# A change to a kernel

A Trainium2 kernel in raw Bass. Each change is traced through the code before it is run; then its result is given, and at the end why.

## The inputs

The reference program's inputs, by name, type and shape:

~~~text
x: float32 [8, 128, 256]
ctx_2048: float32 [8, 128, 256]
mask_Bx1x2048_fk1: float32 [8, 1, 256]
mask_BxS2_bk0: bool [8, 128]
L0_xattn_Wq: float32 [128, 128]
L0_xattn_bq: float32 [128]
L0_xattn_Wk: float32 [128, 128]
L0_xattn_bk: float32 [128]
L0_xattn_Wv: float32 [128, 128]
L0_xattn_bv: float32 [128]
L0_ffn_gate_w: float32 [256, 8]
L0_ffn_gate_b: float32 [8]
L0_ffn_w1: float32 [8, 256, 1024]
L0_ffn_b1: float32 [8, 1024]
L0_ffn_w2: float32 [8, 1024, 256]
L0_ffn_b2: float32 [8, 256]
L1_xattn_context_lens: int32 [1]
L1_xattn_Wq: float32 [256, 256]
L1_xattn_bq: float32 [256]
L1_xattn_gq: float32 [256]
L1_xattn_Wk: float32 [256, 256]
L1_xattn_bk: float32 [256]
L1_xattn_gk: float32 [256]
L1_xattn_Wv: float32 [256, 256]
L1_xattn_bv: float32 [256]
L1_xattn_Wk_img: float32 [256, 256]
L1_xattn_bk_img: float32 [256]
L1_xattn_gk_img: float32 [256]
L1_xattn_Wv_img: float32 [256, 256]
L1_xattn_bv_img: float32 [256]
L1_xattn_Wo: float32 [256, 256]
L1_xattn_bo: float32 [256]
L1_ffn_W1: float32 [1024, 256]
L1_ffn_b1: float32 [1024]
L1_ffn_W2: float32 [256, 1024]
L1_ffn_b2: float32 [256]
L1_ffn_s_act1: float32 [1]
L1_ffn_s_act2: float32 [1]
L2_xattn_Wq: float32 [256, 2048]
L2_xattn_Wk: float32 [256, 2048]
L2_xattn_Wv: float32 [256, 2048]
L2_xattn_Wo: float32 [2048, 256]
L2_ffn_W: float32 [256, 256]
L2_ffn_b: float32 [256]
L2_ffn_lora_A: float32 [8, 16, 256]
L2_ffn_lora_B: float32 [8, 256, 16]
L2_ffn_gate_w: float32 [8, 256]
L2_ffn_gate_b: float32 [8]
L3_ffn_attn_norm_w: float32 [256]
L3_ffn_q_w: float32 [2048, 256]
L3_ffn_k_w: float32 [512, 256]
L3_ffn_v_w: float32 [512, 256]
L3_ffn_o_w: float32 [256, 2048]
L3_ffn_q_norm_w: float32 [128]
L3_ffn_k_norm_w: float32 [128]
L3_ffn_ffn_norm_w: float32 [256]
L3_ffn_gate_w: float32 [8, 256]
L3_ffn_wg: float32 [8, 176, 256]
L3_ffn_wu: float32 [8, 176, 256]
L3_ffn_wd: float32 [8, 256, 176]
~~~

## The kernel

This version passes the check below. Parts that the changes do not touch are left out, as marked.

~~~python
from contextlib import ExitStack
import numpy as np
import concourse.bass as bass
from concourse import mybir
F32 = mybir.dt.float32
BF16 = mybir.dt.bfloat16
U8 = mybir.dt.uint8
U32 = mybir.dt.uint32
I32 = mybir.dt.int32
ALU = mybir.AluOpType
ACT = mybir.ActivationFunctionType
AX = mybir.AxisListType
B, T, D = 8, 128, 256
NT = B * T
KD = D // 128
# ... lines 16 to 42 left out
def rows(ap, n=128):
    return ap.broadcast_to([n, ap.shape[-1]])
def build(nc, x, ctx, ctxT, mask, maskT, kvmask, a_wqT, a_wkT, a_wvT, a_bq, a_bk, a_bv, a_sel,
# ... lines 46 to 50 left out
    with ex:
        def sb(name, shape, dt=F32):
            return ex.enter_context(nc.sbuf_tensor(name, shape, dt))
        def sem(name):
            return ex.enter_context(nc.semaphore(name))
        P = ex.enter_context(nc.psum_tensor("P", [128, 8, 512], F32))
# ... lines 57 to 60 left out
        CT = sb("CT", [128, KD, NT + T])
# ... lines 62 to 74 left out
        ld_x, ld_c, ld_id = sem("ld_x"), sem("ld_c"), sem("ld_id")
        cst_p, cst_v = sem("cst_p"), sem("cst_v")
        ln_st, ln_mv, ln_ve, ln_rs, xn_ready = map(
            sem, ("ln_st", "ln_mv", "ln_ve", "ln_rs", "xn_ready"))
        tb_pe, tb_ev = sem("tb_pe"), sem("tb_ev")
        g_step, g_exp = sem("g_step"), sem("g_exp")
# ... lines 81 to 100 left out
        def transposes_pe(pe, s, src):
            for b in range(B):
                pe.wait_ge(xn_ready, B * s + b + 1)
                if B * (s - 1) + b >= 2:
                    pe.wait_ge(tb_ev, B * (s - 1) + b - 1)
# ... lines 106 to 109 left out
        def transposes_act(act, s):
            for b in range(B):
                act.wait_ge(tb_pe, B * (s - 1) + b + 1)
                act.activation(XNT[:, :, b * T:b * T + T],
                               P[:, b % 2, 0:256].rearrange("p (k t) -> p k t", k=KD),
                               ACT.Copy).then_inc(tb_ev, 1)
# ... lines 116 to 148 left out
        (a_ld, a_msk, a_exs, a_exd, a_one, a_zero, a_qk, a_qkf, a_p, a_parts, a_scr, a_p1, a_max, a_m, a_x,
         a_mp, a_mt, a_mtc, a_mrow, a_p2, a_e, a_pv, a_cc, a_v, a_vp, a_rt, a_rz, a_o, a_ot, a_tmq) = (
            sem("a_" + n) for n in ("ld msk exs exd one zero qk qkf p parts scr p1 max m x mp mt mtc mrow p2 e "
                                    "pv cc v vp rt rz o ot tmq").split())
        a_stk = [[sem(f"a_stk{p}{half}") for half in range(2)] for p in range(3)]
        LEAD = H + 8
        STEPS = B * H + LEAD + 16
        a_ldv, a_qb, a_ve, a_ab, a_free = map(sem, ("a_ldv", "a_qb", "a_ve", "a_ab", "a_free"))
        def s0_loads(sp):
# ... lines 158 to 162 left out
            for dst, src in ((wqT, a_wqT), (wkT, a_wkT), (bqk[:, 0:1], a_bq), (bqk[:, 1:2], a_bk),
                             (CX[:, 0:2, :], ctx_cbt[:, 0:2, :]), (TMf[:, 0:2 * D], rows(mask_row[:, 0:2 * D]))):
                sp.dma_start(dst, src).then_inc(a_ld, 16)
# ... lines 166 to 168 left out
            for dst, src in ((wvT, a_wvT), (bvb, rows(a_bv)), (tmT, maskT), (selm, a_sel),
                             (TMf[:, 2 * D:], rows(mask_row[:, 2 * D:]))):
                sp.dma_start(dst, src).then_inc(a_ldv, 16)
        def s0_extra(eng, n, half):
            p, h0 = n % 3, 8 * half
            for e, S in enumerate((QS, KS)):
                eng.dma_start(S[p][72:90, h0:h0 + 8, :], SCRE[n, e].rearrange("r (a t) -> r a t", a=1)
                              .broadcast_to([18, 8, D])).then_inc(a_stk[p][half], 16)
        def s0_stack(sp, n, half):
# ... lines 178 to 182 left out
            for i in range(3):
                q = SCR[n, i, 0].rearrange("(d h) t -> d (h t)", h=H)[:, cols]
                k = SCR[n, :, 1].rearrange("j (d h) t -> d j (h t)", h=H)[:, :, cols]
                sp.dma_start(QS[p][24 * i:24 * i + 24, h0:h0 + 8, :].rearrange("p h t -> p (h t)"),
                             q.rearrange("d (a n) -> d a n", a=1).broadcast_to([8, 3, 8 * D])).then_inc(done, 16)
# ... lines 188 to 210 left out
        def s0_pe(pe):
# ... lines 212 to 221 left out
            def values(n):
                if n == 0:
                    pe.wait_ge(a_ldv, 80)
                else:
                    pe.wait_ge(a_mtc, n)
                for c in range(2):
                    v = pe.matmul(P[:, 6, c * 128:c * 128 + 128], CX[:, n, c * 128:c * 128 + 128], wvT,
                                  start=True, stop=True)
                v.then_inc(a_v, 1)
# ... lines 231 to 239 left out
            def turned(n, h):
# ... lines 241 to 247 left out
                elif i >= DRAIN:
                    pe.wait_ge(a_max, H * B)
                elif i >= 2:
# ... lines 251 to 299 left out
            for step in range(STEPS):
# ... lines 301 to 308 left out
                if h == 6 and n < B:
                    values(n)
# ... lines 311 to 321 left out
        def s0_masks(dve):
# ... lines 323 to 335 left out
            for i in range(3):
                for w in range(2):
                    dve.tensor_copy(q9[:, w, i], expart[:, i, w:w + 1].broadcast_to([8, 3, D]))
                dve.tensor_copy(k9[:, 0, :, i], expart[:, i, 2:3].broadcast_to([8, 3, D])).then_inc(a_exs, 1)
# ... lines 340 to 349 left out
        def s0_dve(dve):
            def finish(m, h):
# ... lines 352 to 355 left out
                elif h == 3:
# ... lines 357 to 360 left out
                elif h == 4:
                    dve.wait_ge(a_o, m + 1)
                    dve.tensor_tensor(X[:, m, :], X[:, m, :], Ya, ALU.add).then_inc(a_x, 1)
                elif h == 5:
                    dve.wait_ge(a_x, m + 1)
                    dve.bn_stats(lstat[:, 0, :], X[:, m, :]).then_inc(ln_st, 1)
                elif h == 6:
                    dve.wait_ge(ln_st, call + 1)
                    dve.bn_aggr(lmv[:, 0, :], lstat[:, 0, :]).then_inc(ln_mv, 1)
                elif h == 7:
                    dve.wait_ge(ln_mv, call + 1)
                    dve.tensor_scalar(lve[:, 0, :], lmv[:, 0, 1:2], EPS_LN, None, ALU.add).then_inc(ln_ve, 1)
                elif h == 10:
# ... lines 374 to 410 left out
        def s0_act(act):
            def queries_keys(n):
# ... lines 413 to 417 left out
                act.activation(qkb[:, 0, :], P[:, 5, 0:D], ACT.Identity, bias=bqs, scale=float(8.0 ** -0.5))
                act.activation(qkb[:, 1, :], P[:, 5, D:2 * D], ACT.Identity, bias=bqk[:, 1:2]).then_inc(a_qb, 1)
            def values(n):
                act.wait_ge(a_v, n + 1)
                if n > 0:
                    act.wait_ge(a_vp, n)
                act.activation(Vt.rearrange("p c d -> p (c d)"), P[:, 6, 0:256], ACT.Copy).then_inc(a_ve, 1)
# ... lines 425 to 455 left out
            for step in range(STEPS):
# ... lines 457 to 469 left out
                if h == 7 and n < B:
                    values(n)
# ... lines 472 to 479 left out
        def s0_pool(pool):
            def split(n):
# ... lines 482 to 488 left out
                pool.tensor_tensor(qkf, qkb, TM[:, n:n + 1, :].broadcast_to([128, 2, D]), ALU.mult).then_inc(a_qkf, 1)
# ... lines 490 to 504 left out
            def values(n):
                pool.wait_ge(a_ve, n + 1)
                if n >= 2:
                    pool.wait_ge(a_pv, 4 * (n - 2) + 4)
                if n == 0:
                    pool.wait_ge(a_zero, 2)
                    pool.wait_ge(a_ldv, 80)
                pool.tensor_tensor(Vt, Vt, bvb.rearrange("p (a d) -> p a d", a=1).broadcast_to([128, 2, 128]),
                                   ALU.add).then_inc(a_cc, 1)
                pool.wait_ge(a_cc, n + 1)
                for c in range(2):
                    for ii in range(2):
                        to = VP[n % 2][:, c].rearrange("p (s a r) d -> p s a r d", s=2, a=2)
                        of = Vt[:, c, :].rearrange("p (s a r d) -> p s a r d", s=2, a=2, d=8)
                        t = pool.tensor_scalar(to[:, :, ii, :, 16 * ii:16 * ii + 8], of[:, :, ii, :, :],
                                               tmT[:, n, c:c + 1], None, ALU.mult)
                t.then_inc(a_vp, 1)
# ... lines 522 to 528 left out
            for n in range(B + 3):
# ... lines 530 to 540 left out
                if n < B:
                    values(n)
# ... lines 543 to 587 left out
        (b_ld, b_lg, b_lgT, b_lt, b_LG, b_cT, b_cTs, b_up, b_h, b_dn, b_acc) = (
            sem("b_" + n) for n in "ld lg lgT lt LG cT cTs up h dn acc".split())
        b_w = [sem("b_w0"), sem("b_w1"), sem("b_w2")]
# ... lines 591 to 596 left out
        def gates(dve, c, on_exp, with_all, chosen=None):
# ... lines 598 to 602 left out
            def over_e(v):
                return v.rearrange("p (b a) -> p b a", a=1).broadcast_to([128, B, NE])
# ... lines 605 to 608 left out
            mine = v.rearrange("p (b e a) -> p b e a", b=B, a=1).broadcast_to([128, B, NE, NE])
            other = (ge if on_exp else LG)
            o = other.rearrange("p b (a e) -> p b a e", a=1).broadcast_to([128, B, NE, NE])
# ... lines 612 to 614 left out
            step(dve.tensor_tensor(gt[1].rearrange("p (b e) f -> p b (e f)", b=B),
                                   gt[1].rearrange("p (b e) f -> p b (e f)", b=B),
                                   low.rearrange("p (a n) -> p a n", a=1).broadcast_to([128, B, NE * NE]), ALU.mult))
# ... lines 618 to 632 left out
        def logits_pe(pe, c, weights, loaded, pe_done, act_done, turned):
            pe.wait_ge(loaded[0], loaded[1])
            for t in range(2):
                pe.wait_ge(tb_ev, B * (c - 1) + 4 * t + 4)
# ... lines 637 to 648 left out
        def s1_sp0(sp):
            for dst, src in ((gw, b_gate.rearrange("(k p) e -> p k e", p=128)), (gbb, rows(b_gateb)),
                             (low, rows(lower)), (upperf, b_upper), (b2w, b_b2),
                             (CT[:, :, 0:NT], ctxT.rearrange("(k p) n -> p k n", p=128))):
                sp.dma_start(dst, src).then_inc(b_ld, 16)
# ... lines 654 to 696 left out
        def ranks_pe(pe, done):
            seen = sel.rearrange("p b e -> p (b e)")
            pe.matmul(P[:, 7, 0:B * NE], upper, seen, start=True, stop=False)
            for b in range(B - 1):
                pe.matmul(P[:, 7, NE * b + NE:B * NE].rearrange("p (b e) -> p b e", e=NE), ones_b,
                          sel[:, b:b + 1, :].broadcast_to([128, B - 1 - b, NE]), start=False, stop=(b == B - 2))
# ... lines 703 to 711 left out
        def s1_pe(pe):
# ... lines 713 to 721 left out
            def bias(b):
                at = (b % 2) * D
                pe.matmul(P[:, BIAS[b // 2], at:at + D], combT[:, b * T:b * T + T], b2w, start=True,
                          stop=True).then_inc(b_dn, 1)
            pe.wait_ge(b_cTs, 1)
            for b in range(4):
                bias(b)
# ... lines 729 to 731 left out
            for b in range(4, B):
                bias(b)
            def turn(j):
                pe.wait_ge(b_xg[j % 4], 16 * (j // 4) + 16)
                if j >= 2:
                    pe.wait_ge(b_xt, XT0 + j - 1)
                for k in range(KD):
                    m = pe.transpose(P[:, 4 + j % 2, k * 128:k * 128 + 128], xg[j % 4][:, k * 128:k * 128 + 128], idf[:, :])
                m.then_inc(b_tr, 1)
# ... lines 741 to 760 left out
            turn(0)
            turn(1)
            up(0)
            pe.wait_ge(b_acc, B)
            for j in range(NB):
                if j + 2 < NB:
                    turn(j + 2)
# ... lines 768 to 770 left out
        def s1_act(act):
# ... lines 772 to 778 left out
            for j in range(NB):
                for f in range(FC):
# ... lines 781 to 784 left out
                    act.activation(hT[j % 2][:, f, :], P[:, 2 * (j % 2) + f // 4, f % 4 * 128:f % 4 * 128 + 128],
                                   ACT.Gelu_apprx_tanh, bias=w1x[j % 3][:, 2 * F0 + f:2 * F0 + f + 1]).then_inc(b_h, 1)
        def route_dve(dve, pos, pos0, rank, rank0, loaded, at):
# ... lines 788 to 792 left out
            def over_b(v):
                return v.rearrange("p (b a) -> p b a", a=1).broadcast_to([128, B, NE])
            def over_e(v):
                return v.rearrange("p (a e) -> p a e", a=1).broadcast_to([v.shape[0], B, NE])
            def over_j(v):
                return v.rearrange("p (i a) -> p i a", a=1).broadcast_to([128, 2 * B, NB])
            dve.wait_ge(rank, rank0 + 1)
            dve.wait_ge(loaded, at)
            step(dve.tensor_tensor(nb8, P[:, 6, 0:NE].rearrange("p (e a) -> p e a", a=1).broadcast_to([128, NE, NE]),
# ... lines 802 to 809 left out
            dve.tensor_tensor(ends, nb[0:1].rearrange("p (a e) -> p a e", a=1).broadcast_to([1, NB, NE]),
                              blocks[0:1].rearrange("p (j a) -> p j a", a=1).broadcast_to([1, NB, NE]),
# ... lines 812 to 822 left out
            step(dve.tensor_tensor(inblock[:, :, 0, :], blocks.rearrange("p (a j) -> p a j", a=1)
                                   .broadcast_to([128, 2 * B, NB]), over_j(jAB.rearrange("p w b -> p (w b)")), ALU.is_equal))
            dve.tensor_scalar(inblock[:, :, 1, :], inblock[:, :, 0, :], part[:, 0:1], None, ALU.mult)
            dve.tensor_tensor(inblock[:, :, 2, :], inblock[:, :, 0, :], over_j(tile16), ALU.mult)
            step(dve.tensor_tensor(inlane, lanes.rearrange("p (a l) -> p a l", a=1).broadcast_to([128, 2 * B, 128]),
                                   lAB.rearrange("p w (b a) -> p (w b) a", a=1).broadcast_to([128, 2 * B, 128]),
# ... lines 829 to 843 left out
        def s1_dve(dve):
            dve.wait_ge(b_lt, 1)
            dve.wait_ge(b_ld, 96)
            dve.tensor_tensor(LG, P[:, 4, 0:B * NE].rearrange("p (b e) -> p b e", b=B),
                              gbb.rearrange("p (a e) -> p a e", a=1).broadcast_to([128, B, NE]), ALU.add).then_inc(b_LG, 1)
# ... lines 849 to 915 left out
        def before(n, k=1, j=None):
# ... lines 917 to 924 left out
        c_qT = [ar2.view([128, 4, T]) for _ in range(2)]
        c_kb = [ar2.view([128, KD, 4, T]) for _ in range(2)]
# ... lines 927 to 934 left out
        cw = ar3.view([128, KD, 3 * D])
# ... lines 936 to 938 left out
        hm = sm.view([128, 4])
        after = Arena(big3)
        after.at = ar3.at
# ... lines 942 to 948 left out
        d_b1c = sm.view([128, FC])
        d_bs = [sm.view([128, FC]) for _ in range(4)]
        d_sc = sm.view([128, 16])
        d_am = sm.view([128, 2])
        SCRM = nc.dram_tensor("scr_m", (128, 2), F32, kind="Internal").ap()
        (d_ld, d_st, d_q, d_up, d_h, d_hs, d_hq_, d_dn, d_yb, d_acc) = (
            sem("d_" + n) for n in "ld st q up h hs hq dn yb acc".split())
        c_m = [sm.view([128, 8]) for _ in range(2)]
        c_sst, c_vet, c_rst = (sm.view([128, 2, 2]) for _ in range(3))
# ... lines 958 to 963 stand in the diff
        for m in range(B):
            ORDER += [("attend", m + 2)] * (m + 2 < B) + [("feed", m)]
        LN23 = {what: i for i, what in enumerate(ORDER)}
        FED = 6
        TURNS23 = []
        TURNED = {}
        for k in range(B + 1):
            TURNS23 += [("attend", k - 1)] * (0 <= k - 1 < B) + [("feed", k - 3)] * (0 <= k - 3 < FED)
            TURNED[k] = 2 * B + len(TURNS23)
        TB23 = {what: 2 * B + i + 1 for i, what in enumerate(TURNS23)}
        FEED_BANK = [7] * FED + [6] * (B - FED)
        def s2_sp(sp):
            sp.wait_ge(xn_ready, 2 * B)
            for dst, src in ((cw, c_w.rearrange("(k p) n -> p k n", p=128)),
                             (cwo, c_wo.rearrange("(k p) n -> p k n", p=128)), (cbqk, rows(c_bqk)),
                             (cgqk, rows(c_gqk)), (cbv, rows(c_bv)), (cbo, rows(c_bo)), (hm, head16)):
                sp.dma_start(dst, src).then_inc(c_ld, 16)
            for dst, src in ((d_w1f, d_w1.rearrange("(k p) f -> p k f", p=128)),
                             (d_w2f, d_w2.rearrange("(f p) d -> p f d", p=128)), (d_b1c, d_b1), (d_b2b, rows(d_b2)),
                             (d_sc[:, 0:1], rows(d_s1)), (d_sc[:, 1:2], rows(d_s2))):
                sp.dma_start(dst, src).then_inc(d_ld, 16)
        D_READY = 43
        def prepare(dve, j):
# ... lines 987 to 1014 left out
            elif j == 3:
                step(dve.tensor_reduce(d_am[:, 1:2], w2, AX.X, ALU.max, apply_absolute_value=True), 2)
            elif j == 9:
# ... lines 1018 to 1025 left out
            elif j == 10:
                step(ts(w1, w1, d_sc[:, 4:5], 7.0, ALU.mult, ALU.min), 10)
            elif j == 11:
                step(ts(w1, w1, -8.0, ROUND, ALU.max, ALU.add), 11)
            elif j == 12:
                step(ts(q1, w1, ROUND, None, ALU.subtract), 12)
            elif j == 13:
                step(ts(w2, w2, d_sc[:, 5:6], 7.0, ALU.mult, ALU.min), 13)
            elif j == 14:
                step(ts(w2, w2, -8.0, ROUND, ALU.max, ALU.add), 14)
            elif j == 15:
                step(ts(q2, w2, ROUND, None, ALU.subtract), 15)
            elif j == 16:
                limit(d_b1c, d_sc[:, 10:11], b1a, 16)
            elif j == 17:
                rounded(b1a, b1r, b1m, 20)
            elif j == 18:
                signed(d_b1c, d_sc[:, 12:13], b1r, b1s, 25)
            elif j == 19:
                limit(d_b2b, d_sc[:, 11:12], b2a_, 30)
            elif j == 20:
                rounded(b2a_, b2r, b2m, 34)
            elif j == 21:
                signed(d_b2b, d_sc[:, 9:10], b2r, b2s, 39)
        QK_BANK, V_BANK = ([4 * (n == 1) + i for n in range(B)] for i in range(2))
        def s23_pe(pe):
            def project_context(n):
# ... lines 1053 to 1064 stand in the diff
                    t = pe.matmul(P[:, QK_BANK[n], 0:D], XNT[:, k, n * T:n * T + T], cw[:, k, 0:D], start=(k == 0),
                                  stop=(k == KD - 1))
                t.then_inc(c_pj, 1)
            def turn_routed(b):
                pe.wait_ge(xn_ready, 2 * B + b + 1)
                if b > 0:
                    pe.wait_ge(tb_ev, B + b)
                for k in range(KD):
                    t = pe.transpose(P[:, 7, k * T:k * T + T], XN[:, b, k * 128:k * 128 + 128], idf[:, :])
                t.then_inc(tb_pe, 1)
            def turn(n):
                pe.wait_ge(c_qkn, n + 1)
                for j in range(4):
                    t = pe.transpose(P[:, QK_BANK[n], j * T:j * T + T], c_qn[:, j // 2, j % 2 * 128:j % 2 * 128 + 128], idf[:, :])
                t.then_inc(c_tr, 1)
            def scores(h):
                n, c = divmod(h, 2)
                pe.wait_ge(c_qkT, n + 1)
                pe.wait_ge(c_kbd, h + 1)
                if h == 1:
                    pe.wait_ge(c_qkT, 2)
                    pe.wait_ge(c_v, 2)
# ... lines 1087 to 1089 left out
                for i in range(2):
                    half = slice(64 * i, 64 * i + 64)
                    t = pe.matmul(P[:, 2 + 2 * c + i, :], c_qT[n % 2][half, c, :], c_kb[n % 2][half, c], start=True,
                                  stop=True)
                t.then_inc(c_s, 1)
            def turn_probs(h):
                pe.wait_ge(c_exp, h + 1)
                for j in range(8):
                    t = pe.transpose(P[:, 2 + 2 * (h % 2) + j // 4, j % 4 * T:j % 4 * T + T], c_ex[h % 2][:, j, :],
                                     idf[:, :])
                t.then_inc(c_t, 1)
            def weigh(h):
                n, c = divmod(h, 2)
                pe.wait_ge(c_PT, h + 1)
                pe.wait_ge(c_PTv, h + 1)
                pe.wait_ge(c_v, n + 1)
                if c == 0 and n > 0:
                    pe.wait_ge(c_x, n)
                for what in range(2):
                    for i in range(2):
                        for r in range(4):
                            j = 2 * r + i
                            t = pe.matmul(P[32 * r:32 * r + 32, 6, c * D + what * T:c * D + what * T + T],
                                          c_one[:, i, :] if what else c_vp[n % 3][:, 8 * c + j, :],
                                          c_pt[h % 2][:, j, :], start=(i == 0), stop=(i == 1))
                t.then_inc(c_pv, 1)
            def output(n):
                pe.wait_ge(c_o, 2 * n + 2)
                for k in range(KD):
                    t = pe.matmul(P[:, 6, 0:D], c_OT[:, k, :], cwo[:, k, :], start=(k == 0), stop=(k == KD - 1))
                t.then_inc(c_y, 1)
            def turn_rows(k, bank):
                turns = [what for what in (("attend", k - 1), ("feed", k - 3)) if what in TB23]
# ... lines 1123 to 1129 stand in the diff
                    for j in range(KD):
                        t = pe.transpose(P[:, bank, i * D + j * T:i * D + j * T + T], XN[:, n, j * 128:j * 128 + 128],
                                         idf[:, :])
                    t.then_inc(tb_pe, 1)
            def up(n, i):
                if i == 0:
                    pe.wait_ge(d_q, 3 * n + 3)
                    if n == FED:
                        pe.wait_ge(c_x, B)
                    elif n > 0:
                        pe.wait_ge(d_yb, n)
                else:
                    pe.wait_ge(d_h, 2 * n + 1)
                for f in range(4):
                    for k in range(KD):
                        t = pe.matmul(P[:, FEED_BANK[n], f * T:f * T + T],
                                      d_w1q[:, k, 512 * i + 128 * f:512 * i + 128 * f + 128], d_xq[n % 2][:, k, :],
                                      start=(k == 0), stop=(k == KD - 1))
                t.then_inc(d_up, 1)
            def down(n):
                pe.wait_ge(d_hq_, 2 * n + 2)
                for f in range(FC):
# ... lines 1152 to 1159 stand in the diff
                if 0 <= w + 1 < HALVES:
                    scores(w + 1)
                if 0 <= w < HALVES:
                    turn_probs(w)
                if not odd:
                    if 0 <= k - 1 < B:
# ... lines 1166 to 1180 stand in the diff
                if 0 <= k - 2 < B:
                    up(k - 2, odd)
                if 0 <= w < HALVES:
                    weigh(w)
                if 1 <= w + 5 < B:
                    turn_routed(w + 5)
            return output, turn_rows, up, down
        def s23_act(act):
            def copy_probs(h):
                act.wait_ge(c_t, h + 1)
                if h >= 2:
                    act.wait_ge(c_pv, h - 1)
                act.activation(c_pt[h % 2][:, 0:4, :].rearrange("p j t -> p (j t)"), P[:, 2 + 2 * (h % 2), :],
                               ACT.Copy).then_inc(c_PT, 1)
            def exps(h):
# ... lines 1196 to 1198 left out
                for j in range(8):
                    t = act.activation(c_ex[h % 2][:, j, :], P[:, 2 + 2 * (h % 2) + j // 4, j % 4 * T:j % 4 * T + T],
                                       ACT.Exp, bias=c_m[h % 2][:, j:j + 1])
                t.then_inc(c_exp, 1)
            def squares(n):
                act.wait_ge(c_qkf, n + 1)
                if n > 0:
                    act.wait_ge(c_ss, n)
                if n >= 2:
                    act.wait_ge(c_ve, n - 1)
                for a in range(2):
                    t = act.activation(c_junk[:, a, :], c_qk[:, a, :], ACT.Square, accum_out=c_sst[:, n % 2, a:a + 1])
                t.then_inc(c_ss, 1)
            def copy_qk(n):
                act.wait_ge(c_tr, n + 1)
                if n >= 2:
                    act.wait_ge(c_s, 2 * n - 2)
                    act.wait_ge(c_kbd, 2 * n - 2)
                act.activation(c_qT[n % 2].rearrange("p j t -> p (j t)"), P[:, QK_BANK[n], :], ACT.Copy).then_inc(c_qkT, 1)
            def copy_rows(k, bank):
                act.wait_ge(tb_pe, TURNED[k])
                for i, (what, n) in enumerate((("attend", k - 1), ("feed", k - 3))):
                    if (what, n) in TB23:
                        act.activation(XNT[:, :, n * T:n * T + T],
                                       P[:, bank, i * D:i * D + D].rearrange("p (k t) -> p k t", k=KD),
                                       ACT.Copy).then_inc(tb_ev, 1)
            def relu(n, i):
# ... lines 1226 to 1228 left out
                for f in range(4):
                    t = act.activation(d_hf[:, 4 * i + f, :], P[:, FEED_BANK[n], f * T:f * T + T], ACT.Relu,
                                       bias=d_b1c[:, 4 * i + f:4 * i + f + 1], scale=d_sc[:, 12:13])
                t.then_inc(d_h, 1)
            def copy_routed(b):
                act.wait_ge(tb_pe, B + b + 1)
                act.activation(XNT[:, :, b * T:b * T + T], P[:, 7, 0:D].rearrange("p (k t) -> p k t", k=KD),
                               ACT.Copy).then_inc(tb_ev, 1)
            act.wait_ge(d_st, D_READY)
            copy_routed(0)
            for w in WINDOWS:
                k, odd = divmod(w, 2)
                if 0 <= w < HALVES:
                    copy_probs(w)
# ... lines 1243 to 1255 stand in the diff
                    copy_routed(w + 5)
            return copy_rows, relu
        def s23_dve(dve):
            def bias(n):
                dve.wait_ge(c_pj, n + 1)
                if n > 0:
                    dve.wait_ge(c_ss, n)
# ... lines 1263 to 1268 stand in the diff
                    pair = lambda v: v.rearrange("p (q i d) -> p q i d", i=2, d=16)[:, :, i, :]
                    t = dve.tensor_tensor(c_vp[n % 3].rearrange("p (q i) d -> p q i d", i=2)[:, :, i, 16 * i:16 * i + 16],
                                          pair(P[:, V_BANK[n], 0:D]), pair(cbv), ALU.add)
                t.then_inc(c_v, 1)
            def normalise(n):
                dve.wait_ge(c_rs, n + 1)
                dve.wait_ge(c_qkf, n + 1)
                if n > 0:
                    dve.wait_ge(c_tr, n)
                for a in range(2):
                    t = dve.scalar_tensor_tensor(out=c_qn[:, a, :], in0=c_qk[:, a, :], scalar=c_rst[:, n % 2, a:a + 1],
                                                 in1=cgqk[:, a * D:a * D + D], op0=ALU.mult, op1=ALU.mult)
                t.then_inc(c_qkn, 1)
            def maxima(h):
                dve.wait_ge(c_s, h + 1)
# ... lines 1284 to 1288 left out
            def copy_probs(h):
                dve.wait_ge(c_t, h + 1)
                if h >= 2:
                    dve.wait_ge(c_pv, h - 1)
                dve.tensor_copy(c_pt[h % 2][:, 4:8, :].rearrange("p j t -> p (j t)"),
                                P[:, 3 + 2 * (h % 2), :]).then_inc(c_PTv, 1)
            def divide(h):
# ... lines 1296 to 1301 left out
                dve.tensor_tensor(c_OT[:, c, :], P[:, 6, c * D:c * D + T], c_rzt[:, c, :], ALU.mult).then_inc(c_o, 1)
# ... lines 1303 to 1327 left out
                                         op1=ALU.add).then_inc(d_yb, 1)
                dve.wait_ge(d_yb, n + 1)
                dve.tensor_tensor(X[:, n, :], X[:, n, :], d_tmp, ALU.add).then_inc(d_acc, 1)
                moments("feed", n, (d_acc, n + 1))
            first_half(dve, 0)
            routed_row(dve, 0)
            routed_row(dve, 1)
            dve.wait_ge(c_ld, 112)
            dve.wait_ge(c_cb, 1)
            for w in WINDOWS:
# ... lines 1338 to 1349 stand in the diff
                    if 0 <= k - 3 < B:
                        feed(k - 3)
                    if 0 <= k - 1 < B:
# ... lines 1353 to 1364 stand in the diff
                        quantise(k - 2, 1)
                if 2 <= w + 6 < B:
                    routed_row(dve, w + 6)
            return add, quantise, feed, apply
        def s23_pool(pool):
            def rms(n):
                pool.wait_ge(c_ss, n + 1)
                if n >= 2:
                    pool.wait_ge(c_qkn, n - 1)
                pool.tensor_scalar(c_vet[:, n % 2, :], c_sst[:, n % 2, :], 1.0 / D, EPS_RMS, ALU.mult, ALU.add).then_inc(
# ... lines 1375 to 1388 stand in the diff
            def quantise(n):
                pool.wait_ge(tb_ev, TB23["attend", n])
                pool.tensor_scalar(d_xt, XNT[:, :, n * T:n * T + T], d_sc[:, 6:7], 7.0, ALU.mult, ALU.min).then_inc(d_q, 1)
                pool.wait_ge(d_q, 3 * n + 1)
                pool.tensor_scalar(d_xt, d_xt, -8.0, ROUND, ALU.max, ALU.add).then_inc(d_q, 1)
                pool.wait_ge(d_q, 3 * n + 2)
                if n >= 2:
                    pool.wait_ge(d_up, 2 * n - 2)
                pool.tensor_scalar(d_xq[n % 2], d_xt, ROUND, None, ALU.subtract).then_inc(d_q, 1)
            def routed(b):
# ... lines 1399 to 1405 left out
            pool.tensor_scalar(cgqk[:, 0:D], cgqk[:, 0:D], 0.25, None, ALU.mult).then_inc(c_cb, 1)
            pool.wait_ge(c_cb, 1)
            for i in range(2):
                pool.memset(c_one[:, i, 16 * i:16 * i + 16], 1.0)
            routed(0)
            routed(1)
            for w in WINDOWS:
                k, odd = divmod(w, 2)
                if odd and 2 <= w + 6 < B:
                    routed(w + 6)
# ... lines 1416 to 1434 stand in the diff
            for what in (("feed", B - 2), ("feed", B - 1)):
                ln_rsqrt(pool, LN_FIRST + 2 * B + LN23[what], LN23[what] % 2)
        e_wqk = big1[:, 0:8192].rearrange("p (g w k n) -> p g w k n", g=4, w=2, k=KD)
        e_wvs = big1[:, 8192:12288].rearrange("p (g k n) -> p g k n", g=4, k=KD)
        e_wos = big1[:, 12288:16384].rearrange("p (h d) -> p h d", h=H)
        fr2 = Arena(big2)
        def heads3(at):
            return big3[:, at:at + 512].rearrange("p (j t) -> p j t", j=4)
        e_q, e_k, e_pt, e_o = map(heads3, (2304, 2816, 5888, 6400))
# ... lines 1444 to 1446 left out
        (e_ld, e_s, e_qk, e_v, e_t, e_pv, e_y, e_qkT, e_exp, e_PT, e_max, e_bias, e_rz, e_pn, e_vs, e_oT, e_x) = (
            sem("e_" + n) for n in "ld s qk v t pv y qkT exp PT max bias rz pn vs oT x".split())
        SCALE = float(HD ** -0.5)
# ... lines 1450 to 1455 left out
        (f_ld, f_pj, f_one, f_x1, f_g, f_ex, f_c, f_t, f_T, f_y, f_x2) = (
            sem("f_" + n) for n in "ld pj one x1 g ex c t T y x2".split())
# ... lines 1458 to 1463 left out
        (m_ld, m_pre, m_sc, m_a, m_b, m_max, m_exp, m_rz, m_rv, m_pn, m_tr, m_T, m_y, m_x) = (
            sem("m_" + n) for n in "ld pre sc a b max exp rz rv pn tr T y x".split())
# ... lines 1466 to 1487 left out
        h_pq, h_pkv, h_qt, h_kt, h_s, h_t, h_pv, h_y, i_lg, i_lt, i_up, i_dn = pe_again = (
            a_qk, a_p1, a_p2, a_pv, a_v, a_mt, a_ot, c_pj, c_tr, c_s, c_t, c_pv)
        (h_tab, h_h2, h_r1, h_qrd, h_k1, h_k2, h_krd, h_vs, h_max, h_bias, h_rz, h_pn, h_oT, h_hid, h_x,
         i_LG, i_a, i_acc) = dve_again = (
            a_zero, a_one, a_max, a_m, a_x, a_mp, a_mtc, a_exs, a_free, a_rz, a_o, a_tmq, c_qkf, c_v, c_qkn,
# ... lines 1493 to 1497 left out
        h_ld, h_ld2, h_lt, i_ld, i_z = map(sem, ("h_ld", "h_ld2", "h_lt", "i_ld", "i_z"))
# ... lines 1499 to 1529 left out
        def s57_sp(sp):
            sp.wait_ge(xn_ready, 3 * B + LN23["attend", B - 1] + 1)
            for dst, src in ((f_ws, f_w.rearrange("(k p) n -> p k n", p=128)), (f_lbs, f_lb), (f_bs, rows(f_bias))):
                sp.dma_start(dst, src).then_inc(f_ld, 16)
            sp.dma_start(m_u8, rows(kvmask)).then_inc(m_ld, 16)
            sp.wait_ge(xn_ready, 5 * B)
            for dst, src in ((h_an, rows(h_norm)), (h_fn, rows(i_norm)), (h_qw, rows(h_qn)), (h_kw, rows(h_kn)),
                             (h_c, h_cos), (h_sn, h_sin), (h_ca, causal)):
                sp.dma_start(dst, src).then_inc(h_lt, 16)
# ... lines 1539 to 1541 left out
            for dst, src in ((h_wks, h_wk), (h_wvs, h_wv)):
                sp.dma_start(dst, src.rearrange("(k p) n -> p k n", p=128)).then_inc(h_ld, 16)
# ... lines 1544 to 1553 left out
        def s47_pe(pe, last_rows):
# ... lines 1555 to 1563 left out
            def keys4(m):
                b, g = divmod(m, 4)
                for j in range(4):
                    for k in range(KD):
                        t = pe.matmul(P[:, 1, j * T:j * T + T], e_wqk[:, g, 1, k, j * 128:j * 128 + 128],
                                      CT[:, k, b * T:b * T + T], start=(k == 0), stop=(k == KD - 1))
                t.then_inc(e_qk, 1)
            def values4(m):
# ... lines 1572 to 1574 left out
                for k in range(KD):
                    t = pe.matmul(P[:, 2, :], CT[:, k, b * T:b * T + T], e_wvs[:, g, k, :], start=(k == 0),
# ... lines 1577 to 1599 left out
            def output4(m):
                b, g = divmod(m, 4)
                pe.wait_ge(e_oT, m + 1)
                if m == 0:
                    pe.wait_ge(tb_ev, TURNED[B])
# ... lines 1605 to 1621 left out
            def second(G):
                if row_at(G, 5) is not None:
# ... lines 1624 to 1627 left out
                    else:
                        pe.wait_ge(tb_ev, 4 * B)
                    turn_rows("lora", b, XN[:, b, :])
                elif row_at(G, 7) is not None:
# ... lines 1632 to 1636 left out
                elif row_at(G, 8) is not None:
                    b = row_at(G, 8)
                    pe.wait_ge(xn_ready, XN_AT["lora", b])
                    pe.wait_ge(tb_ev, TB_AT["memory", b] - 1)
                    turn_rows("memory", b, XN[:, b, :])
                elif row_at(G, 10) is not None:
# ... lines 1643 to 1646 left out
            def third(G):
                if row_at(G, 5) is not None:
                    b = row_at(G, 5)
                    pe.wait_ge(tb_ev, TB_AT["lora", b])
# ... lines 1651 to 1656 left out
                elif row_at(G, 7) is not None:
# ... lines 1658 to 1660 left out
                elif row_at(G, 8) is not None:
                    b = row_at(G, 8)
                    pe.wait_ge(tb_ev, TB_AT["memory", b])
                    for k in range(KD):
                        t = pe.matmul(P[:, 6, 0:T], XNT[:, k, b * T:b * T + T], CT[:, k, b * T:b * T + T],
                                      start=(k == 0), stop=(k == KD - 1))
                    t.then_inc(m_sc, 1)
                elif row_at(G, 10) is not None:
# ... lines 1669 to 1671 left out
            def keys(b):
                if b > 0:
                    pe.wait_ge(h_vs, b)
                pe.wait_ge(tb_ev, TB_AT["grouped", b])
# ... lines 1676 to 1679 left out
            def values(b):
                pe.wait_ge(h_kT, b + 1)
                for k in range(KD):
                    t = pe.matmul(P[:, 1, :], XNT[:, k, b * T:b * T + T], h_wvs[:, k, :], start=(k == 0),
                                  stop=(k == KD - 1))
                t.then_inc(h_pkv, 1)
            def queries(m):
# ... lines 1687 to 1690 left out
                if g == 0:
                    pe.wait_ge(tb_ev, TB_AT["grouped", b])
# ... lines 1693 to 1696 left out
            def turn(bank, src, done):
                for j in range(4):
                    t = pe.transpose(P[:, bank, j * T:j * T + T], src[:, j, :], idf[:, :])
                t.then_inc(done, 1)
            def turn_keys(b):
                pe.wait_ge(h_krd, b + 1)
                turn(1, h_kr, h_kt)
            def turn_queries(m):
# ... lines 1705 to 1707 left out
                turn(3, h_qr[m % 2], h_qt)
# ... lines 1709 to 1720 left out
            def turn_probs(m):
# ... lines 1722 to 1724 left out
                turn(5, h_pr[m % 2], h_t)
# ... lines 1726 to 1750 left out
            pe.wait_ge(tb_ev, TURNED[B - 1])
# ... lines 1752 to 1760 left out
            for m in range(NM):
# ... lines 1762 to 1794 left out
                if m == LAST:
                    values(0)
# ... lines 1797 to 1808 left out
            for m in range(NM):
# ... lines 1810 to 1833 left out
                if b + 1 < B and g == 3:
                    values(b + 1)
# ... lines 1836 to 1838 left out
        def s47_act(act, last_rows):
# ... lines 1840 to 1846 left out
            def exps4(m):
# ... lines 1848 to 1850 left out
                for j in range(4):
                    t = act.activation(e_p[m % 2][:, j, :], P[:, 3 + m % 2, j * T:j * T + T], ACT.Exp,
                                       bias=e_bi[m % 2][:, j:j + 1], scale=SCALE, accum_out=e_z[m % 2][:, j:j + 1])
# ... lines 1854 to 1859 left out
            def copy_rows(what, b):
                act.wait_ge(tb_pe, TB_AT[what, b])
                act.activation(XNT[:, :, b * T:b * T + T], P[:, 6, 0:D].rearrange("p (k t) -> p k t", k=KD),
                               ACT.Copy).then_inc(tb_ev, 1)
            def exps_memory(G):
                if row_at(G, 9) is not None:
# ... lines 1866 to 1869 left out
                    act.activation(m_t, m_s, ACT.Exp, bias=m_mx, accum_out=m_z).then_inc(m_exp, 1)
# ... lines 1871 to 1883 left out
            def second(G):
                if row_at(G, 5) is not None:
                    copy_rows("lora", row_at(G, 5))
                elif row_at(G, 7) is not None:
# ... lines 1888 to 1892 left out
                elif row_at(G, 8) is not None:
                    copy_rows("memory", row_at(G, 8))
                elif row_at(G, 10) is not None:
# ... lines 1896 to 1900 left out
            def squares(bank, junk, out, done):
                for j in range(4):
                    t = act.activation(junk[:, j, :], P[:, bank, j * T:j * T + T], ACT.Square, accum_out=out[:, j:j + 1])
                t.then_inc(done, 1)
            def query_squares(m):
# ... lines 1906 to 1910 left out
                squares(0, h_jq, h_qs[:, m % 4, :], h_qss)
            def key_squares(b):
# ... lines 1913 to 1917 left out
                squares(1, h_jk, h_ks, h_kss)
# ... lines 1919 to 1924 left out
            def exps(m):
# ... lines 1926 to 1928 left out
                for j in range(4):
                    t = act.activation(h_pr[m % 2][:, j, :], P[:, 4 - 2 * (m % 2), j * T:j * T + T], ACT.Exp,
                                       bias=h_bi[m % 2][:, j:j + 1], scale=h_rq[:, m % 4, j:j + 1],
                                       accum_out=h_z[m % 2][:, j:j + 1])
                t.then_inc(h_exp, 1)
            def copy_probs(m):
                act.wait_ge(h_t, m + 1)
                if m > 0:
                    act.wait_ge(h_pv, m)
                act.activation(h_pts.rearrange("p j t -> p (j t)"), P[:, 5, :], ACT.Copy).then_inc(h_PT, 1)
# ... lines 1939 to 1947 left out
            for m in range(NM):
# ... lines 1949 to 1970 left out
                if m == 4:
                    act.wait_ge(tb_pe, 4 * B)
                    for i in range(B - FED):
                        act.activation(XNT[:, :, (FED + i) * T:(FED + i) * T + T],
                                       P[:, 6, i * D:i * D + D].rearrange("p (k t) -> p k t", k=KD),
                                       ACT.Copy).then_inc(tb_ev, 1)
# ... lines 1977 to 1979 left out
            for m in range(NM):
                b, g = divmod(m, 4)
                exps_memory(NM + m)
                copy_probs(m)
# ... lines 1984 to 1998 left out
        def s47_dve(dve, last_rows):
# ... lines 2000 to 2013 left out
            def divide4(m):
# ... lines 2015 to 2017 left out
                dve.tensor_tensor(e_p[m % 2], e_p[m % 2], e_r[m % 2].rearrange("p (j a) -> p j a", a=1)
                                  .broadcast_to([128, 4, T]), ALU.mult).then_inc(e_pn, 1)
# ... lines 2020 to 2033 left out
            def tables():
                dve.wait_ge(h_lt, 112)
                dve.tensor_copy(h_cm, h_ca.rearrange("p (a t) -> p a t", a=1).broadcast_to([128, 4, T])).then_inc(h_tab, 1)
# ... lines 2037 to 2042 left out
            def choose(b):
# ... lines 2044 to 2046 left out
                mine = LG[:, b, :].rearrange("p (e a) -> p e a", a=1).broadcast_to([128, NE, NE])
                dve.wait_ge(f_one, b + 1)
                dve.tensor_reduce(gm[:, 0, b:b + 1], LG[:, b, :], AX.X, ALU.max).then_inc(f_g, 1)
                for i, op in ((0, ALU.is_gt), (1, ALU.is_equal)):
                    dve.tensor_tensor(gt[i][:, NE * b:NE * b + NE, :], row.broadcast_to([128, NE, NE]), mine, op)
# ... lines 2052 to 2059 left out
            def weights(b):
# ... lines 2061 to 2074 left out
                dve.tensor_tensor(f_xc.rearrange("p (e r) -> p e r", e=NE), f_XA.rearrange("p (e r) -> p e r", e=NE),
                                  comb[:, b, :].rearrange("p (e a) -> p e a", a=1).broadcast_to([128, NE, 16]),
# ... lines 2077 to 2085 left out
            def middle(G):
                if row_at(G, 6) is not None:
                    weights(row_at(G, 6))
                elif row_at(G, 9) is not None:
# ... lines 2090 to 2137 left out
            def rotate(bank, C, S, done):
                src = P[:, bank, :].rearrange("p (j d) -> p j d", j=4)
                dve.tensor_tensor(h_t1, src, C.rearrange("p (a d) -> p a d", a=1).broadcast_to([128, 4, 128]), ALU.mult)
                for a in (0, 64):
                    t = dve.tensor_tensor(h_t2[:, :, a:a + 64], src[:, :, 64 - a:128 - a],
                                          S[:, a:a + 64].rearrange("p (a d) -> p a d", a=1).broadcast_to([128, 4, 64]),
# ... lines 2144 to 2155 left out
            def rotate_keys(b):
# ... lines 2157 to 2166 left out
                dve.tensor_tensor(h_kr, h_t1, h_rk.rearrange("p (j a) -> p j a", a=1).broadcast_to([128, 4, T]),
# ... lines 2168 to 2180 left out
            def divide(m):
# ... lines 2182 to 2184 left out
                dve.tensor_tensor(h_pr[m % 2], h_pr[m % 2], h_r[m % 2].rearrange("p (j a) -> p j a", a=1)
                                  .broadcast_to([128, 4, T]), ALU.mult).then_inc(h_pn, 1)
# ... lines 2187 to 2196 left out
            def normalise(b):
                dve.wait_ge(h_yrs, b + 1)
                dve.scalar_tensor_tensor(out=XN[:, b, :], in0=h_hh, scalar=h_yr, in1=h_fn, op0=ALU.mult,
                                         op1=ALU.mult).then_inc(xn_ready, 1)
# ... lines 2201 to 2242 left out
            for m in range(NM):
# ... lines 2244 to 2251 left out
                if b > 0 and g == 1:
                    normalise(b - 1)
# ... lines 2254 to 2266 left out
            normalise(B - 1)
# ... lines 2268 to 2333 left out
        i_w = [sem("i_w0"), sem("i_w1"), i_z] + b_w
# ... lines 2335 to 2380 left out
        def s8_pe(pe):
# ... lines 2382 to 2388 left out
            def turn(j):
                pe.wait_ge(i_xs[j % NG], IXS0[j % NG] + 16 * (j // NG) + 16)
                if j >= 2:
                    pe.wait_ge(i_xt, IXT0 + j - 1)
                for k in range(KD):
                    m = pe.transpose(P[:, 4 + j % 2, k * 128:k * 128 + 128], i_xg[j % NG][:, k * 128:k * 128 + 128],
                                     idf[:, :])
                m.then_inc(i_tr, 1)
# ... lines 2397 to 2422 left out
            turn(0)
            turn(1)
            up(0)
            turn(2)
            up(1)
            turn_hidden(0)
            for j in range(NB):
                if j + 3 < NB:
                    turn(j + 3)
# ... lines 2432 to 2552 left out
        def _(dve):
# ... lines 2554 to 2566 left out
            dve.memset(CT[:, :, NT:], 0.0)
# ... lines 2568 to 2648 left out
~~~

## The check

Each version is built for the chip and then run in the instruction-level simulator with its race detector on. The run must end, and the outputs must be finite and agree with the reference within bounds. A version can fail by a data race, a semaphore race, a deadlock, NaN or inf, wrong values, a read of memory that it has not written, or a refusal by the build. The simulator fills memory that was never written with NaN and refuses most reads of bytes that still belong to an earlier tile.

## Change 1, to the kernel above

~~~diff
--- before.py
+++ after.py
@@ -958,6 +958,7 @@
         (c_ld, c_pj, c_tr, c_s, c_t, c_pv, c_y, c_qkf, c_v, c_qkn, c_mx, c_PTv, c_rz, c_o, c_x, c_ss, c_qkT, c_exp,
          c_PT, c_cb, c_ve, c_rs, c_kbd) = (
             sem("c_" + n) for n in ("ld pj tr s t pv y qkf v qkn mx PTv rz o x ss qkT exp PT cb ve rs kbd").split())
+        c_vj = sem("c_vj")
         HALVES = 2 * B
         WINDOWS = range(-4, 2 * B)
         ORDER = [("attend", 0), ("attend", 1)]
@@ -1053,12 +1054,16 @@
                 if n >= 2:
                     pe.wait_ge(c_qkT, n)
                     pe.wait_ge(c_v, n)
-                if n >= 4:
-                    pe.wait_ge(tb_ev, TURNED[n - 3])
-                for w, dst in ((1, P[:, QK_BANK[n], D:2 * D]), (2, P[:, V_BANK[n], 0:D])):
-                    for k in range(KD):
-                        pe.matmul(dst, CT[:, k, n * T:n * T + T], cw[:, k, w * D:w * D + D], start=(k == 0),
+                for k in range(KD):
+                    pe.matmul(P[:, QK_BANK[n], D:2 * D], CT[:, k, n * T:n * T + T], cw[:, k, D:2 * D], start=(k == 0),
+                              stop=(k == KD - 1))
+            def project_values(n):
+                if n >= 3:
+                    pe.wait_ge(tb_ev, TURNED[n - 2])
+                for k in range(KD):
+                    t = pe.matmul(P[:, V_BANK[n], 0:D], CT[:, k, n * T:n * T + T], cw[:, k, 2 * D:3 * D], start=(k == 0),
                                   stop=(k == KD - 1))
+                t.then_inc(c_vj, 1)
             def project_rows(n):
                 pe.wait_ge(tb_ev, B + n + 1)
                 for k in range(KD):
@@ -1123,7 +1128,7 @@
                 pe.wait_ge(tb_ev, TURNED[k - 1])
                 pe.wait_ge(xn_ready, 3 * B + max(LN23[what] for what in turns) + 1)
                 if bank == 1:
-                    pe.wait_ge(c_v, min(k + 3, B))
+                    pe.wait_ge(c_v, min(k + 2, B))
                 else:
                     pe.wait_ge(d_yb, FED)
                 for i, (what, n) in enumerate(turns):
@@ -1152,8 +1157,9 @@
                     t = pe.matmul(P[:, FEED_BANK[n], 0:D], d_hq[:, f, :], d_w2q[:, f, :], start=(f == 0), stop=(f == FC - 1))
                 t.then_inc(d_dn, 1)
             pe.wait_ge(c_ld, 112)
-            project_context(0)
-            project_context(1)
+            for n in range(2):
+                project_context(n)
+                project_values(n)
             turn_routed(0)
             for w in WINDOWS:
                 k, odd = divmod(w, 2)
@@ -1166,15 +1172,18 @@
                         output(k - 1)
                     if 0 <= k - 3 < B:
                         down(k - 3)
-                    if 2 <= k + 2 < B:
-                        project_context(k + 2)
-                        project_rows(k + 2)
+                    if 2 <= k + 1 < B:
+                        turn(k + 1)
                     elif k == -2:
                         project_rows(0)
                 else:
                     if 0 <= k - 1 < B:
                         turn_rows(k, 1)
-                    if 0 <= k + 2 < B:
+                    if 2 <= k + 2 < B:
+                        project_context(k + 2)
+                        project_rows(k + 2)
+                        project_values(k + 2)
+                    elif k + 2 in (0, 1):
                         turn(k + 2)
                     if k == -2:
                         project_rows(1)
@@ -1243,13 +1252,17 @@
                 if 0 <= w + 1 < HALVES:
                     exps(w + 1)
                 if not odd:
-                    if 0 <= k + 2 < B:
+                    if k + 2 in (0, 1):
                         squares(k + 2)
+                    if 2 <= k + 1 < B:
+                        copy_qk(k + 1)
                 else:
                     if 0 <= k - 1 < B:
                         copy_rows(k, 1)
-                    if 0 <= k + 2 < B:
+                    if k + 2 in (0, 1):
                         copy_qk(k + 2)
+                    elif 2 <= k + 2 < B:
+                        squares(k + 2)
                 if 0 <= k - 2 < B:
                     relu(k - 2, odd)
                 if 1 <= w + 5 < B:
@@ -1263,6 +1276,7 @@
                     dve.wait_ge(c_qkn, n)
                 dve.tensor_tensor(c_qk.rearrange("p a d -> p (a d)"), P[:, QK_BANK[n], :], cbqk, ALU.add).then_inc(c_qkf, 1)
             def values(n):
+                dve.wait_ge(c_vj, n + 1)
                 if n >= 3:
                     dve.wait_ge(c_pv, 2 * n - 4)
                 for i in range(2):
@@ -1338,12 +1352,14 @@
                 k, odd = divmod(w, 2)
                 if 0 <= w + 1 < HALVES:
                     maxima(w + 1)
-                if odd and 0 <= k + 2 < B:
+                if 0 <= w < HALVES:
+                    copy_probs(w)
+                if odd and k + 2 in (0, 1):
                     normalise(k + 2)
+                if not odd and 2 <= k + 1 < B:
+                    normalise(k + 1)
                 if odd and 0 <= w - 1 < HALVES:
                     divide(w - 1)
-                if 0 <= w < HALVES:
-                    copy_probs(w)
                 if not odd:
                     if 0 <= k - 1 < B:
                         add(k - 1)
@@ -1353,12 +1369,15 @@
                         apply("attend", k - 1)
                     if 0 <= k - 3 < B:
                         apply("feed", k - 3)
-                    if 0 <= k + 2 < B:
+                    if k + 2 in (0, 1):
                         bias(k + 2)
                         values(k + 2)
                 else:
                     if 0 <= k - 2 < B:
                         quantise(k - 2, 0)
+                    if 2 <= k + 2 < B:
+                        bias(k + 2)
+                        values(k + 2)
                     if 0 <= w < HALVES:
                         divide(w)
                     if 0 <= k - 2 < B:
@@ -1375,14 +1394,13 @@
                     c_ve, 1)
                 pool.wait_ge(c_ve, n + 1)
                 pool.tensor_tensor(c_rst[:, n % 2, :], c_vet[:, n % 2, :], mhalf[:, 0:2], ALU.pow).then_inc(c_rs, 1)
-            def diagonal(n):
+            def diagonal(n, c):
                 pool.wait_ge(c_qkT, n + 1)
-                for c in range(KD):
-                    if n >= 2:
-                        pool.wait_ge(c_s, 2 * n - 3 + c)
-                    pool.tensor_tensor(c_kb[n % 2][:, c], c_qT[n % 2][:, 2 + c:3 + c, :].broadcast_to([128, 4, T]),
-                                       hm.rearrange("p (j a) -> p j a", a=1).broadcast_to([128, 4, T]),
-                                       ALU.mult).then_inc(c_kbd, 1)
+                if n >= 2:
+                    pool.wait_ge(c_s, 2 * n - 3 + c)
+                pool.tensor_tensor(c_kb[n % 2][:, c], c_qT[n % 2][:, 2 + c:3 + c, :].broadcast_to([128, 4, T]),
+                                   hm.rearrange("p (j a) -> p j a", a=1).broadcast_to([128, 4, T]),
+                                   ALU.mult).then_inc(c_kbd, 1)
             def bias(n):
                 pool.wait_ge(xn_ready, 2 * B + n + 1)
                 pool.tensor_tensor(X[:, n, :], X[:, n, :], cbo, ALU.add).then_inc(c_cb, 1)
@@ -1416,19 +1434,26 @@
                 if not odd:
                     if 0 <= k - 1 < B:
                         ln_rsqrt(pool, LN_FIRST + 2 * B + LN23["attend", k - 1], LN23["attend", k - 1] % 2)
+                    if 2 <= k + 1 < B:
+                        diagonal(k + 1, 0)
                     if 0 <= k - 3 < B:
                         ln_rsqrt(pool, LN_FIRST + 2 * B + LN23["feed", k - 3], LN23["feed", k - 3] % 2)
-                    if 0 <= k + 2 < B:
+                    if 2 <= k + 1 < B:
+                        diagonal(k + 1, 1)
+                    if k + 2 in (0, 1):
                         rms(k + 2)
                     if 2 <= w + 6 < B:
                         routed(w + 6)
                 else:
                     if 0 <= k < B:
                         bias(k)
-                    if 0 <= k + 2 < B:
-                        diagonal(k + 2)
+                    if k + 2 in (0, 1):
+                        for c in range(KD):
+                            diagonal(k + 2, c)
                     if 0 <= k - 1 < B:
                         quantise(k - 1)
+                    if 2 <= k + 2 < B:
+                        rms(k + 2)
             for what in (("attend", B - 1), ("feed", B - 3)):
                 ln_rsqrt(pool, LN_FIRST + 2 * B + LN23[what], LN23[what] % 2)
             quantise(B - 1)
~~~

### Trace

1. Hunks, in order.
- New semaphore `c_vj`.
- `project_context` keeps the key matmuls (`QK_BANK`) and loses its `tb_ev` wait; new `project_values` writes `V_BANK`, waits `tb_ev >= TURNED[n - 2]`, raises `c_vj`.
- `turn_rows`, bank 1: `c_v` threshold drops to `min(k + 2, B)`.
- PE prologue: `project_values(0)`, `(1)` added.
- PE loop: for n ≥ 2, projections move to the odd window w = 2n−3, `turn(n)` to the even window w = 2n−2.
- ACT loop: `squares(n)` to w = 2n−3, `copy_qk(n)` to w = 2n−2.
- DVE `values` waits on `c_vj`.
- DVE loop: `copy_probs(w)` (banks 3 and 5, `c_PTv`) moves ahead of `normalise` and `divide(w - 1)` (bank 6); `normalise(n)` to w = 2n−2.
- DVE loop: `bias`, `values` to w = 2n−3.
- Pool `diagonal` takes `c` as an argument.
- Pool loop: `diagonal(n, c)` to w = 2n−2, `rms(n)` to w = 2n−3.

2. Constants. `QK_BANK` is 0 except 4 for n = 1; `V_BANK` is 1 except 5 for n = 1. `TURNED` for k = 0..8 is 16, 17, 18, 20, 22, 24, 26, 28, 30. The last agrees with 16 + 8 + `FED`. The operands of all moved instructions are unchanged; `c_vj` adds one semaphore and no memory.

3. Bank 1. Can `project_values(n)` overwrite turned rows not yet copied? It follows `turn_rows(n - 2, 1)` in the same window. For n = 3 it waits `tb_ev >= 17`, which `copy_rows(1, 1)` gives; n = 5 waits for 20, n = 7 for 24. For n = 2 the bank last held values of row 0, and `pe.wait_ge(c_v, n)` in `project_context(2)` covers that read. Can `turn_rows(k, 1)` overwrite values unread? The last projection before it is row k+1. For k = 1 the wait is `c_v >= 3`, which is `values(2)`; k = 6 and k = 7 wait for 8, which is `values(7)`. The lowered threshold fits the new order, and `dve.wait_ge(c_vj, n + 1)` orders the read after the write.

4. Bank 0. The removed `tb_ev` wait protected bank 1 only. `project_context(n)` waits `c_qkT >= n`, that is `copy_qk(n - 1)` at w = 2n−4. `bias(n)` waits `c_pj >= n + 1`, raised by the last matmul of `project_rows(n)`. The Trainium skill, "TensorE: Matmul & The Clock Gate", states that matmuls start and end in program order, so the key matmuls are covered. `turn(n)` waits `c_qkn >= n + 1`, and `normalise(n)` waits `c_qkf >= n + 1`, so the bias read of the bank is over. No open access remains here.

5. Counter order. `c_ss`, `c_rs`, `c_qkf`, `c_v` rise at w = −4, −2, 1, 3, …, 11. `c_qkn`, `c_tr`, `c_qkT` rise at w = −3, −1, 2, 4, …, 12. `c_kbd` rises twice in each of the latter windows. Every n from 0 to 7 occurs once, in order. `scores(4)` at w = 3 needs `c_qkT >= 3` and `c_kbd >= 5`, both from w = 2; `scores(14)` at w = 13 needs 8 and 15, from w = 12. `diagonal(n, c)` keeps `c_s >= 2n − 3 + c`, the last reader of its slot.

6. Is there a cycle in an even window, w = 4 (k = 2)? PE reaches `turn(3)` after `output(1)`, which needs `c_o >= 4` from `divide(3)` at w = 3. `normalise(3)` needs `c_rs >= 4` from `rms(3)` at w = 3 and stands ahead of `add(1)`. `copy_qk(3)` needs `c_tr >= 4`, `c_s >= 4`, `c_kbd >= 4`, all available. Pool's `diagonal(3, 0)` then proceeds. At w = 6, `ln_rsqrt` for the feed row stands behind `diagonal(4, 0)`, but `turn(4)` does not depend on DVE's `apply`, which is issued after `normalise(4)`. The chain runs forward.

7. Odd window, w = 5 (k = 2). `turn_rows(2, 1)` needs `xn_ready` from w = 4. `copy_rows(2, 1)` releases `project_values(4)`. `bias(4)` needs `c_pj >= 5`, `c_ss >= 4`, `c_qkn >= 4`; `squares(4)` follows it, then `rms(4)`. `relu(0, 1)` comes after `squares(4)`, and DVE's `quantise(0, 1)` comes after `bias(4)`. The waits inside DVE's `quantise`, `relu` and `exps`, and those of `maxima` beyond `c_s`, are left out. The printed lines show no cycle.

8. The move of DVE's `copy_probs`. Bank 6 is written by `weigh(h)` at `P[32 * r:32 * r + 32, 6, c * D + what * T:...]`, r = 0..3, so in all four quadrants. It is read by `divide(h)` at `P[:, 6, c * D:c * D + T]`. For odd h, `weigh` waits on `c_PT`, `c_PTv` and `c_v` only; the `c_x` wait requires `c == 0`. In the old odd window DVE ran `divide(w - 1)` and then `copy_probs(w)`, so `pe.wait_ge(c_PTv, h + 1)` was met by an instruction queued behind the bank 6 read. Now `c_PTv` reaches w + 1 before `divide(w - 1)` is issued.

9. Does another wait order `weigh(1)` after `divide(0)`? PE at w = 1 runs:
- `scores(2)`, `turn_probs(1)`: `c_qkT >= 2`, `c_kbd >= 3`, `c_exp >= 2`.
- `project_context(2)`: `c_qkT >= 2`, `c_v >= 2` (w = −2).
- `project_rows(2)`: `tb_ev >= 11` (w = −3).
- `project_values(2)`: no wait.
- `weigh(1)`: `c_PT >= 2`, `c_PTv >= 2`, `c_v >= 1`.

DVE at w = 1 runs `maxima(2)`, `copy_probs(1)`, `divide(0)`, `bias(2)`. `c_PT >= 2` comes from ACT's `copy_probs(1)`, which waits on `c_t` alone. None of these thresholds needs a DVE instruction at or after `divide(0)`. The further waits of `scores` are left out; `maxima(2)` waits `c_s >= 3` and stands ahead of `divide(0)`, so `scores(2)` cannot depend on it.

10. Could `divide(0)` instead wait for `weigh(1)`? Its waits are left out and the diff does not touch them. In the old order `divide(0)` preceded `copy_probs(1)`, which `weigh(1)` needs, so a wait for `c_pv >= 2` there would have hung. The reverse order is therefore absent too.

11. So `weigh(1)` writes columns 256:512 of bank 6 while `divide(0)` reads columns 0:128 of the same bank and quadrants. The Trainium skill, "PSUM — Partial Sum Buffer", states that two engines on one bank and quadrant collide even at disjoint columns. Middle trip, w = 7: `turn_rows(3, 1)` waits `c_v >= 5` (w = 5) and `xn_ready` from w = 6, and `up(1, 1)` waits `d_h >= 3` from w = 6; `weigh(7)` stays unordered with `divide(6)`. At w = 15, `weigh(15)` and `divide(14)` are the same pair.

12. Even h is unaffected: `weigh(2)` waits `c_x >= 1`, downstream of `output(0)` and `c_o >= 2`. `copy_probs` keeps `c_pv >= h − 1` for its `c_pt` slot.

13. Weighing. Banks 0 and 1, the counters and the wait chains hold on the printed lines. One fault was found: the missing order between PE's write and DVE's read of bank 6, present in every odd window and first met at w = 1. The columns differ, so no byte is shared; the check lists a PSUM bank conflict as a data race. Whether the two accesses overlap in time depends on the schedule, but nothing orders them on any schedule. The forecast is failure by a bank conflict between `weigh(1)` and `divide(0)`.

Verdict before the run: it fails with a data race (chance of passing: 14 in 100).

### Result

The version failed with a data race.

~~~text
PsumBankConflict: PSUM bank conflict (core 0): PE WRITE(P) and the earlier DVE READ(P) both use PSUM bank 6, partitions 0-31, and nothing orders them: the earlier instruction is DVE instruction #485 and engine PE is only synchronized with DVE instructions through #484.
Prior Instruction I-6003 : DVE Reciprocal wait:S[c_pv]>=1 out=[dt.float32@big2_set+6464:[[10240, 128], [1, 128]]] in=[dt.float32@P_set+3200:[[4096, 128], [1, 128]]]  update:S[c_rz]++1
Current Instruction I-11069 :  PE Matmult wait:S[c_v]>=1 out=[dt.float32@P_set+3328:[[4096, 32], [1, 128]]] in=[dt.float32@big3_set+8960:[[10800, 128], [1, 128]], dt.float32@big2_set+4864:[[10240, 128], [1, 32]]] start_tensor_calc=True stop_tensor_calc=False tile_size=(128, 32) tile_position=(0, 0) 
~~~

## Trying a fix

Steps 8 to 11 found it. Offset 3328 is weigh(1)'s write at bank 6, column 256; 3200 is divide(0)'s Reciprocal read at column 128. The read, DVE #485, must precede the c_PTv increment: divide(w - 1) goes before copy_probs(w), which may still precede normalise.

~~~diff
--- before.py
+++ after.py
@@ -1353,4 +1353,6 @@
                 if 0 <= w + 1 < HALVES:
                     maxima(w + 1)
+                if odd and 0 <= w - 1 < HALVES:
+                    divide(w - 1)
                 if 0 <= w < HALVES:
                     copy_probs(w)
@@ -1359,6 +1361,4 @@
                 if not odd and 2 <= k + 1 < B:
                     normalise(k + 1)
-                if odd and 0 <= w - 1 < HALVES:
-                    divide(w - 1)
                 if not odd:
                     if 0 <= k - 1 < B:
~~~

In each odd window from w = 1, `c_PTv` again rises behind both reads of `divide(w - 1)`, as in the passing kernel, so `weigh(w)` follows them. `divide(w - 1)` needs only the previous window's `weigh`, so no cycle arises. No count or allocation changes, and even windows keep `copy_probs` before `normalise`. The remaining risk is a second fault in the moved projections or in left-out waits; the printed bank and counter orders hold, so a pass is likely. Chance of passing: 88 in 100.

The patched version passed the check.

The pass confirms, in the simulator and not on a chip, that the restored order closes the conflict and leaves no other that the check finds. The patch cures the fault. It gives up the early `copy_probs(w)` in odd windows; even windows keep it ahead of `normalise`.

"must precede the c_PTv increment" is too strong: a wait on `c_o` in `weigh` would order the write too. Naming the `Reciprocal` as `divide(0)`'s, and "needs only the previous window's `weigh`", rest partly on left-out lines.

## Why change 1 failed

The rule comes from the Trainium skill, "PSUM — Partial Sum Buffer": two engines on one bank and quadrant collide even at disjoint columns. Before the change, the queue position of `divide(w - 1)` ahead of `copy_probs(w)` protected the reads.

On a chip, harm needs the accesses to overlap: that page gives status 1004 and mostly wrong data for the colliding reader. Overlap is likely, since `copy_probs(w)` can release `weigh(w)` just as `divide(w - 1)` starts (not run).

The trace in hindsight. Step 8 decided it, by finding that `c_PTv` no longer stands behind `divide(w - 1)`; steps 9 to 11 excluded other orderings. One detail needs a limit: step 4 places `copy_qk(n - 1)` at w = 2n−4, which holds for n ≥ 3 only; for n = 2, `copy_qk(1)` runs at w = −1. The step's conclusion stands. Step 13 says that the check lists a PSUM bank conflict as a data race; the printed check names a data race but no bank conflict, and it is the result that reports the conflict as one.

Steps 8 and 11 cite only the printed read, columns 0:128; the reported read is the `Reciprocal` at columns 128:256, likely in left-out lines of `divide`. Step 10 inferred the waits of `divide(0)`; the message shows `c_pv>=1`, which agrees. Steps 6, 7, 9 and 12 rested partly on left-out waits. The patched version's pass settles, for the simulator, the doubts on cycles and on banks 0 and 1. The failing run stopped at the first pair, so it did not show those at w = 7 and w = 15; in the patched version they are ordered. The trace named no second fault, and the pass shows none.

To carry over. When instructions are reordered on one engine, check for each semaphore they raise which earlier accesses, reads or writes, a waiting engine was covered against only by the old queue position. In PSUM, compare two engines' accesses by bank and quadrant, not by column.
